# A change to a kernel

A Trainium2 kernel in raw Bass. Each change is traced through the code before it is run; then its result is given, and at the end why.

## The inputs

From the reference program:

~~~python
kernel_name = 'mk_adj_ffn_d1_adj_r2_e188a3'
~~~

The reference program's inputs, by name, type and shape:

~~~text
x: float32 [3327, 128]
adj: float32 [3327, 3327]
L0_gnn_gat_W: float32 [3, 128, 128]
L0_gnn_gat_a: float32 [3, 256, 1]
L0_gnn_edge_Wih: float32 [384, 128]
L0_gnn_edge_Whh: float32 [384, 128]
L0_gnn_edge_bih: float32 [384]
L0_gnn_edge_bhh: float32 [384]
L0_gnn_node_Wih: float32 [384, 128]
L0_gnn_node_Whh: float32 [384, 128]
L0_gnn_node_bih: float32 [384]
L0_gnn_node_bhh: float32 [384]
L0_ffn_gamma: float32 [128]
L0_ffn_beta: float32 [128]
L0_ffn_Wr: float32 [128, 8]
L0_ffn_br: float32 [8]
L0_ffn_W1: float32 [8, 128, 256]
L0_ffn_b1: float32 [8, 256]
L0_ffn_W2: float32 [8, 256, 128]
L0_ffn_b2: float32 [8, 128]
~~~

## The kernel

This version passes the check below. Parts that the changes do not touch are left out, as marked.

~~~python
from contextlib import ExitStack
import concourse.bass as bass
from concourse import mybir
import numpy as np
N = 3327
H = 128
HEADS = 3
TILES = -(-N // 128)
NP = TILES * 128
CHUNK = 512
FIRST = NP % CHUNK
CHUNKS = [(0, FIRST)] + [(c, CHUNK) for c in range(FIRST, NP, CHUNK)]
QUADS = [(t, min(t + 4, TILES)) for t in range(0, TILES, 4)]
NQ = len(QUADS)
THIRDS = ((0, 8), (8, 16), (16, TILES))
SLOT = 8
# ... lines 17 to 27 left out
SCORES = 2 * HEADS
# ... lines 29 to 33 left out
LEVELS = 14
LH = HEADS * LEVELS
# ... lines 36 to 42 left out
def host_constants():
    ident = np.eye(128, dtype=np.float32)
    sum_parts = np.zeros((128, 32), np.float32)
# ... lines 46 to 50 left out
    level_at = np.tile(-(np.arange(LH) % LEVELS + 0.5), (128, 1)).astype(np.float32)
    level_sum = np.zeros((128, LH), np.float32)
# ... lines 53 to 63 left out
        self.engine, self.semaphore, self.value = engine, semaphore, 0
    def done(self, instruction):
        instruction.then_inc(self.semaphore, 1)
        self.value = self.value + 1
        self.engine.wait_ge(self.semaphore, self.value)
# ... lines 69 to 91 left out
    def after(self, semaphore, who, name, back=0):
# ... lines 93 to 103 left out
def graph_layer_kernel(nc, x, x_t, adj_rows, adj_cols, diag, ident_in, sum_parts_in, level_at_in,
                       level_sum_in, pick_expert_in, iota_in, gat_w, gat_w_t, gat_a, edge_wih_t, edge_whh_t, edge_bih,
# ... lines 106 to 113 left out
    with ctx:
        def sb(name, shape, dt=f32):
            return ctx.enter_context(nc.sbuf_tensor(name, shape, dt))
        def sem(name):
            return ctx.enter_context(nc.semaphore(name))
        psum = ctx.enter_context(nc.psum_tensor("psum", [128, 8 * 512], f32))
        bank = [psum[:, b * 512:(b + 1) * 512] for b in range(8)]
        h = sb("h", [128, TILES, HE])
        h_t = sb("h_t", [128, NP])
        support = sb("support", [128, NP])
        big = sb("big", [128, TILES * CHUNK])
        rows = sb("rows", [128, 2 * HEADS, NP])
        rowbuf, heads = rows[:, 0:HEADS, :], rows[:, HEADS:2 * HEADS, :]
        work = sb("work", [128, 12 * CHUNK])
        node_w = sb("node_w", [128, 2, 3 * H])
        u_parts = sb("u_parts", [128, TILES, 2 * UW], bf16)
        ident = sb("ident", [128, 128])
        off_diag = sb("off_diag", [128, 128])
        zero_bf = sb("zero_bf", [128, 2], bf16)
        bn = sb("bn", [128, TILES, 6])
        stats = sb("stats", [128, 6, TILES])
# ... lines 135 to 141 stand in the diff
        levels = sb("levels", [128, LH])
        ends = sb("ends", [32, 2, len(CHUNKS)])
        end_all = sb("end_all", [32, 2])
        end_row = sb("end_row", [32, 2, 8])
        end_bc = sb("end_bc", [128, 2, 8])
        span = sb("span", [128, HEADS])
        width = sb("width", [128, 3])
        beyond = sb("beyond", [1, 2, HEADS])
        denom = sb("denom", [128, HEADS, TILES])
        inv_denom = sb("inv_denom", [128, HEADS, TILES])
        row_max = sb("row_max", [128, 3])
        table_out = sb("table_out", [128, 1])
        by_row = sb("by_row", [HEADS * TILES, 3, 128])
        sum_parts = sb("sum_parts", [128, 32])
        att_vec = sb("att_vec", [128, HEADS, 2])
        w_att = sb("w_att", [128, SCORES])
        flag_f = sb("flag_f", [1, 2])
        flag = sb("flag", [1, 1], i32)
        first_rows = node_w[:, :, :].rearrange("p k f -> p (k f)").rearrange("p (i n) -> p i n", i=HEADS)
        h_feat = h[:, :, 0:H]
        x_nodes = support[:, :].rearrange("p (t f) -> p t f", f=H)
        gat_wt_sb = heads[:, 1, 0:HEADS * H].rearrange("p (i f) -> p i f", i=HEADS)
        NU = TILES * SCORES
        u_all = heads[:, 2, 0:NU].rearrange("p (t i s) -> p t i s", i=HEADS, s=2)
        u_f32 = heads[:, 2, NU:2 * NU].rearrange("p (t i s) -> p t i s", i=HEADS, s=2)
        u_part = heads[:, 2, 2 * NU:3 * NU].bitcast(bf16)[:, 0:NU]\
            .rearrange("p (t i s) -> p t i s", i=HEADS, s=2)
        mask_main = rows[:, :, :].rearrange("p i n -> p (i n)").bitcast(fp8).rearrange("p (t n) -> p t n", n=NP)
        mask_tail = work[:, 4480:6144].bitcast(fp8).rearrange("p (t n) -> p t n", n=NP)
        MAIN = 2 * HEADS * 4
        minus = work[:, 0:1024].bitcast(fp8).rearrange("p (b t c) -> p b t c", b=2, t=4)
        scaled = work[0:32, 1024:2048].rearrange("p (b c) -> p b c", b=2)
        score_parts = work[:, 2048:2560]
        scores = work[0:32, 2560:3584].rearrange("p (b c) -> p b c", b=2)
        HALF = PREP * LH
        apart_by = [work[:, k * HALF:(k + 1) * HALF].rearrange("p (t i b) -> p t i b", i=HEADS, b=LEVELS)
                    for k in range(2)]
        inside = [work[:, k * HALF:(k + 1) * HALF].rearrange("p (t i b) -> p t i b", i=HEADS, b=LEVELS)
                  for k in range(2, 4)]
# ... lines 181 to 186 stand in the diff
        masked = [big[:, (2 + i) * NP:(3 + i) * NP] for i in range(2)]
        edge_mask = row[1]
        masked_minus = work[:, 0:NP]
        RING = 2 * SLOT + 2
        ring = big[:, 0:RING * CHUNK].rearrange("p (t c) -> p t c", t=RING)
        wadj = big[:, RING * CHUNK:(RING + 2 * HEADS) * CHUNK].rearrange("p (b i c) -> p b i c", b=2, i=HEADS)
        wexp = work[:, :].rearrange("p (b i c) -> p b i c", b=SLOTS, i=HEADS)
# ... lines 194 to 200 left out
        (x_feat, xn, w1_f, w2_f) = carve(
            big[:, 0:RING * CHUNK + 2 * HEADS * CHUNK], [NP, NP, E * HID, E * HID])
        (wih_n, whh_n) = (node_w[:, k, :] for k in range(2))
        (wih_e, whh_e) = carve(big[:, (RING + 2 * HEADS) * CHUNK:], [3 * H] * 2)
# ... lines 205 to 208 left out
        (diag_bc, gates_t, gates_half, pick_f) = carve(
            rowbuf.rearrange("p i n -> p (i n)"), [NP, NP, NP // 2, E * 128 // 2])
        gates_bf = gates_half.bitcast(bf16)
        pick_bf = pick_f.bitcast(bf16).rearrange("p (e c) -> p e c", e=E)
        (gw_f, bias_in_f, bias_f, gamma_sb, beta_sb, wr_sb, br_bc, b1_f, b2_sb, iota) = carve(
            u_parts[:, :, :].rearrange("p t c -> p (t c)").bitcast(f32),
            [HEADS * H, 12, 6, 1, 1, E, E, E * HALVES, H, E])
# ... lines 216 to 219 left out
        gru_tmp = work[:, 0:2 * 7 * BLOCK].rearrange("p (b k n) -> p b k n", b=2, k=7)
        x_nm = heads[:, 2, :].rearrange("p (t f) -> p t f", f=H)
        RW = TILES * E
        (logit, rest, hot1, hot2, spare_f, gate, gbf_f, gparts_f, small_f) = carve(
            work[:, 0:4096], [RW] * 6 + [RW // 2, STAT * RW, 6 * TILES])
        logit, rest, hot1, hot2, picked, gate = (
            v.rearrange("p (t e) -> p t e", e=E) for v in (logit, rest, hot1, hot2, spare_f, gate))
        gbf = gbf_f.bitcast(bf16).rearrange("p (t e) -> p t e", e=E)
        gparts = gparts_f.rearrange("p (t q e) -> p t q e", q=STAT, e=E)
        first, second, where, gap, w_first, w_second = (small_f[:, k * TILES:(k + 1) * TILES] for k in range(6))
        act_f = work[:, 4096:4096 + 4 * BLOCK]
        act_h = act_f.rearrange("p (b a n) -> p b a n", b=2, a=HALVES)
# ... lines 232 to 237 stand in the diff
        var_ready, root_ready = sem("var_ready"), sem("root_ready")
        v_psum, v_ready, u_clear, u_psum, u_ready = (sem(n) for n in (
            "v_psum", "v_ready", "u_clear", "u_psum", "u_ready"))
        a_in = [sem(f"a_in{i}") for i in range(3)]
        a_clear, a_mask, a_used, a_kept = (sem(f"a_{n}") for n in ("clear", "mask", "used", "kept"))
        e_used, e_kept = sem("e_used"), sem("e_kept")
        s_psum, s_scaled, s_ready, s_stored = sem("s_psum"), sem("s_scaled"), sem("s_ready"), [sem("s_stored0"), sem("s_stored1")]
        c_psum, c_ready, f_ready = sem("c_psum"), sem("c_ready"), sem("f_ready")
        ends_ready, ends_psum = sem("ends_ready"), sem("ends_psum")
        r_in_signed, r_free_signed = sem("r_in_signed"), sem("r_free_signed")
        r_max, r_exp, r_order = sem("r_max"), sem("r_exp"), sem("r_order")
        by_levels, by_signed = sem("by_levels"), sem("by_signed")
        x_ready, p_ready, w_ready, l_done, l_copied, t_psum, t_free, z_ready, z_exp = (sem(n) for n in (
            "x_ready", "p_ready", "w_ready", "l_done", "l_copied", "t_psum", "t_free", "z_ready", "z_exp"))
        q_ready = sem("q_ready")
        rows_done = sem("rows_done")
        k_ready, k_psum, k_rows, k_stored = (sem(f"k_{n}") for n in ("ready", "psum", "rows", "stored"))
        k_in = [sem(f"k_in{i}") for i in range(3)]
        k_first = sem("k_first")
        d_stored, d_in = sem("d_stored"), [sem("d_in0"), sem("d_in1")]
        g_in = [sem(f"g_in{i}") for i in range(3)]
        g_y, g_e, g_w, g_mm, g_kept = (sem(f"g_{n}") for n in ("y", "e", "w", "mm", "kept"))
        g_clear, g_relu, g_order_dve = (sem(f"g_{n}") for n in ("clear", "relu", "order_dve"))
        early_in, pick_in, pick_ready, late_in, t_ready = (sem(n) for n in (
            "early_in", "pick_in", "pick_ready", "late_in", "t_ready"))
        biases_in = sem("biases_in")
        dense_in = sem("dense_in")
        by_pe, by_act, by_dve, dense_order = sem("by_pe"), sem("by_act"), sem("by_dve"), sem("dense_order")
        n_turned, n_normed, n_back, n_input = (sem(f"n_{n}") for n in ("turned", "normed", "back", "input"))
        l_psum, l_gap, l_weights, l_parts, l_turned, l_gates, l_rows = (
            sem(f"l_{n}") for n in ("psum", "gap", "weights", "parts", "turned", "gates", "rows"))
        m_hid, m_gate, m_act, m_prod, m_used, m_out = (
            sem(f"m_{n}") for n in ("hid", "gate", "act", "prod", "used", "out"))
        m_stored = [sem("m_stored0"), sem("m_stored1")]
        dve_waits, pool_waits = sem("dve_waits"), sem("pool_waits")
        NCH = len(CHUNKS)
        EARLY_LOADS = 10
        parities = range(2)
        GROUPS = [(q, range(4 * q, min(4 * q + 4, TILES))) for q in range(-(-TILES // 4))]
        def row_of(c, i):
            c0, w = CHUNKS[c]
            return first_rows[:, i, :] if c == 0 else rowbuf[:, i, c0:c0 + w]
# ... lines 280 to 285 stand in the diff
            yield THIRDS[2][0] + SLOT, TILES, 2 * SLOT
# ... lines 287 to 312 stand in the diff
            store_scores(NCH - 1)
            def load_third(c, third, to, used, credit, loaded):
                c0, w = CHUNKS[c]
                t0, t1 = THIRDS[third]
                n = 3 * c + third
                if n >= 2:
                    sp.wait_ge(used, TILES * ((n - 2) // 3) + THIRDS[(n - 2) % 3][1] + credit)
                for a, b, at in ((t0, t0 + SLOT, n % 2 * SLOT), (t0 + SLOT, t1, 2 * SLOT)):
                    if a < b:
                        sp.dma_start(to[:, at:at + b - a, 0:w], adj_cols[a * 128:b * 128, c0:c0 + w]
# ... lines 323 to 325 left out
            sp.wait_ge(e_used, TILES * NCH)
            with sp.If(signed > 0):
                for b in parities:
                    sp.wait_ge(s_stored[b], 16 * ((NCH + 1 - b) // 2))
# ... lines 330 to 346 left out
            sp.wait_ge(l_done, NCH)
# ... lines 348 to 353 left out
            for k, src in enumerate((edge_bih, edge_bhh, node_bih, node_bhh)):
                sp.dma_start(bias_in[:, k, :], src.rearrange("(a p) -> p a", p=128),
                             allow_slow_non_contiguous=True).then_inc(biases_in, 16)
            for dst, src in early:
                sp.dma_start(dst, src, allow_slow_non_contiguous=True).then_inc(early_in, 16)
# ... lines 359 to 361 left out
            for c, (c0, w) in enumerate(CHUNKS):
                for third, (t0, t1) in enumerate(THIRDS):
# ... lines 364 to 367 left out
                    if n == 2:
# ... lines 369 to 375 left out
                        to_all(k_in[1], 0, rowbuf, CHUNKS[1][0], CHUNKS[2][0])
                    if n == 3:
                        sp.wait_ge(d_stored, 16)
                        to_all(d_in[0], HEADS, heads, 0, CHUNKS[1][0])
                        to_all(k_in[2], 0, rowbuf, CHUNKS[2][0], NP)
                    if n == 4:
                        to_all(d_in[1], HEADS, heads, CHUNKS[1][0], NP)
                    if n == 5:
                        for dst, src in ((wih_e, edge_wih_t), (whh_e, edge_whh_t), (wih_n, node_wih_t),
                                         (whh_n, node_whh_t)):
                            sp.dma_start(dst, src).then_inc(early_in, 16)
            sp.wait_ge(g_w, TILES * NCH + SLOTS)
            for dst, src in ((x_feat, x_t), (diag_bc, diag.partition_broadcast(128))):
                sp.dma_start(dst, src).then_inc(late_in, 16)
            sp.wait_ge(g_mm, TILES * NCH + FREE)
# ... lines 391 to 401 left out
        def _(pool):
            order = InOrder(pool, pool_order)
            nc.gpsimd.memset(zero_bf[:, :], 0.0).then_inc(consts, 1)
            nc.gpsimd.memset(ones[:, :], 1.0).then_inc(consts, 1)
# ... lines 406 to 410 left out
            def clear_diagonal(c, t, tile):
                c0, w = CHUNKS[c]
                if c0 <= t * 128 < c0 + w:
                    crossed = tile[:, t * 128 - c0:t * 128 - c0 + 128]
                    order.done(nc.gpsimd.affine_select(
                        out=crossed, in_=crossed, compare_op=ALU.not_equal, fill=0.0, base=0,
                        pattern=[[-1, 128]], channel_multiplier=1))
            pool.wait_ge(consts, 4)
# ... lines 419 to 426 stand in the diff
                    at = (3 * c + third) % 2 * SLOT
                    pool.wait_ge(g_in[third], (32 if third == 2 else 16) * (c + 1))
                    for t in range(t0, t1):
                        clear_diagonal(c, t, ring[:, at + t - t0 if t < t0 + SLOT else SLOT + t - t0, :])
                    nc.gpsimd.nop().then_inc(g_clear, 1)
            pool.wait_ge(pick_in, 16)
            nc.gpsimd.tensor_copy(pick_bf[0:32, :, :], pick32[0:32, :, :]).then_inc(pick_ready, 1)
        @block.scalar
        def _(act):
            def root(k):
                act.wait_ge(var_ready, k + 1)
                nc.scalar.activation(stats[:, 1, :], stats[:, 0, :], ACT.Sqrt).then_inc(root_ready, 1)
            def load_table(function):
                nc.scalar.activation(table_out[:, :], zero_bf[:, 0:1], function)
            root(0)
# ... lines 442 to 447 stand in the diff
                c0, w = CHUNKS[c]
                act.wait_ge(e_used, TILES * (c + 1))
                nc.scalar.activation(support[:, c0:c0 + w], bank[2 + c % 2][:, 0:w], ACT.Copy).then_inc(e_kept, 1)
            for c, (c0, w) in enumerate(CHUNKS):
                act.wait_ge(a_used, NQ * (c + 1))
                nc.scalar.activation(score_parts[:, 0:w], bank[c % 2][:, 0:w], ACT.Copy).then_inc(a_kept, 1)
                if c < NCH - 1:
# ... lines 455 to 491 left out
            def spread(c):
                nt = CHUNKS[c][1] // 128
# ... lines 494 to 496 left out
            def level_sums_kept():
                for c, (c0, w) in enumerate(CHUNKS):
# ... lines 499 to 509 left out
            LAST = HEADS - 1
            def exponentials_signed():
                for c, (c0, w) in enumerate(CHUNKS):
                    if c < len(k_in):
                        act.wait_ge(k_in[c], 16)
                    for first, end in ((0, SLOT), (SLOT, TILES)):
                        with act.Fori(0, end - first) as t:
                            act.wait_ge(g_y, t + (TILES * c + first + 1))
                            place = wexp[:, 0:2, :, 0:w].rearrange("p b i c -> p (b i) c")
                            nc.scalar.activation(place, place, ACT.Exp, scale=-1.0).then_inc(g_e, 1)
                        if c == 0 and first == 0:
                            keep_rows()
            def exponentials_plain():
                for c, (c0, w) in enumerate(CHUNKS):
                    def tile(t, k):
                        n = TILES * c
                        slot = (n + k) % SLOTS
                        place = wexp[:, slot, LAST, 0:w]
                        act.wait_ge(g_w, t + (n + 1))
                        nc.scalar.activation(place, row_of(c, LAST), ACT.Relu,
                                             bias=h[:, bass.ds(t, 1), H + SCORES + LAST]).then_inc(g_relu, 1)
# ... lines 531 to 534 left out
                        nc.scalar.activation(place, place, ACT.Exp, bias=shift[:, 0:1], scale=-1.0).then_inc(g_e, 1)
# ... lines 536 to 603 left out
        def _(dve):
            order = InOrder(dve, dve_order)
            roots = []
            def normalise(source, out, done, wait_for, twice=False):
                for q, tiles in GROUPS:
                    wait_for(q)
                    for t in tiles:
                        last = nc.vector.bn_stats(bn[:, t, :], source(t))
                order.done(last)
                mean, inv, value, spare, variance, again = (stats[:, k, :] for k in (2, 1, 0, 3, 4, 5))
                nc.vector.tensor_tensor(mean, bn[:, :, 1], bn[:, :, 4], ALU.add)
                order.done(nc.vector.tensor_tensor(variance, bn[:, :, 2], bn[:, :, 5], ALU.add))
                nc.vector.tensor_tensor(spare, bn[:, :, 1], bn[:, :, 4], ALU.subtract)
                order.done(nc.vector.tensor_scalar(variance, variance, 1.0 / H, None, ALU.mult))
                order.done(nc.vector.tensor_tensor(spare, spare, spare, ALU.mult))
                nc.vector.tensor_scalar(mean, mean, 0.5, None, ALU.mult)
                order.done(nc.vector.scalar_tensor_tensor(out=variance, in0=spare, scalar=0.25, in1=variance,
                                                          op0=ALU.mult, op1=ALU.add))
                def inverse_root():
                    nc.vector.tensor_scalar(value, variance, EPS, None, ALU.add).then_inc(var_ready, 1)
                    roots.append(1)
                    dve.wait_ge(root_ready, len(roots))
                    order.done(nc.vector.reciprocal(inv, inv))
                    order.done(nc.vector.tensor_tensor(spare, inv, inv, ALU.mult))
                    order.done(nc.vector.tensor_tensor(spare, spare, value, ALU.mult))
                    order.done(nc.vector.tensor_scalar(spare, spare, -0.5, 1.5, ALU.mult, ALU.add))
                    order.done(nc.vector.tensor_tensor(inv, inv, spare, ALU.mult))
                inverse_root()
                if twice:
                    order.done(nc.vector.tensor_tensor(variance, variance, inv, ALU.mult))
                    nc.vector.tensor_copy(again, inv)
                    order.done(nc.vector.tensor_tensor(variance, variance, inv, ALU.mult))
                    inverse_root()
                    order.done(nc.vector.tensor_tensor(inv, inv, again, ALU.mult))
                for q, tiles in GROUPS:
                    for t in tiles:
                        last = nc.vector.tensor_scalar(out[:, t, :], source(t), mean[:, t:t + 1], inv[:, t:t + 1],
# ... lines 641 to 653 stand in the diff
                    for m in range(2):
                        at = UW * m + 1 + SCORES * q + HEADS * s
                        nc.vector.tensor_copy(u_parts[:, :, at:at + HEADS], u_part[:, :, :, s ^ m])
                order.done(nc.vector.tensor_copy(u_f32, u_part))
                if q < STAT - 1:
                    order.done(nc.vector.tensor_tensor(u_all, u_all, u_f32, ALU.subtract))
            nc.vector.nop().then_inc(u_ready, 1)
            def make_scores(c):
                c0, w = CHUNKS[c]
# ... lines 663 to 669 left out
                for k, kind in enumerate((ALU.max, ALU.min)):
                    order.done(nc.vector.tensor_reduce(ends[:, k, c:c + 1], scores[:, c % 2, 0:w], AX.X, kind))
            for c, (c0, w) in enumerate(CHUNKS):
                for g, (t0, t1) in enumerate(QUADS):
                    n = NQ * c + g
                    dve.wait_ge(a_clear, 3 * c + min(t0 // SLOT, 2) + 1)
                    if n >= 2:
                        dve.wait_ge(a_used, n - 1)
# ... lines 678 to 685 stand in the diff
            make_scores(NCH - 1)
            for k, kind in enumerate((ALU.max, ALU.min)):
                order.done(nc.vector.tensor_reduce(end_all[:, k:k + 1], ends[:, k, :], AX.X, kind))
            nc.vector.tensor_tensor(end_row[:, :, :], end_all[:, :].unsqueeze(2).broadcast_to([32, 2, 8]),
                                    ident[0:32, 0:8].unsqueeze(1).broadcast_to([32, 2, 8]), ALU.mult)\
                .then_inc(ends_ready, 1)
            dve.wait_ge(ends_psum, 1)
# ... lines 693 to 698 left out
            nc.vector.tensor_scalar(beyond[:, 0, :], end_bc[0:1, 0, 1:1 + HEADS], LARGEST, None, ALU.is_gt)
            nc.vector.tensor_scalar(beyond[:, 1, :], end_bc[0:1, 1, 1:1 + HEADS], -LARGEST, None, ALU.is_lt)
            order.done(nc.vector.tensor_reduce(spare, span[:, :], AX.X, ALU.max))
            order.done(nc.vector.tensor_scalar(step, spare, (1.0 + 1e-6) / LEVELS, None, ALU.mult))
            nc.vector.tensor_reduce(flag_f[:, 0:1], beyond[:, :, :].rearrange("p k i -> p (k i)"), AX.X, ALU.max)
            order.done(nc.vector.tensor_scalar(flag_f[:, 1:2], step[0:1, :], WIDEST, None, ALU.is_gt))
            order.done(nc.vector.tensor_tensor(flag_f[:, 0:1], flag_f[:, 0:1], flag_f[:, 1:2], ALU.add))
            order.done(nc.vector.tensor_tensor(flag_f[:, 0:1], flag_f[:, 0:1], end_bc[0:1, 0, 0:1], ALU.add))
            nc.vector.tensor_copy(flag[:, :], flag_f[:, 0:1]).then_inc(f_ready, 1)
            nc.vector.tensor_scalar(lowest, step, -0.5, SHIFT - 1.0, ALU.mult, ALU.add)
            order.done(nc.vector.scalar_tensor_tensor(
                out=levels_by, in0=level_at[:, :].rearrange("p (i b) -> p i b", i=HEADS), scalar=step,
                in1=end_bc[:, 0, 1:1 + HEADS].unsqueeze(2).broadcast_to([128, HEADS, LEVELS]),
                op0=ALU.mult, op1=ALU.add))
            order.done(nc.vector.tensor_scalar(levels[:, :], levels[:, :], ROUND + SHIFT, ROUND, ALU.add, ALU.subtract))
            dve.wait_ge(f_ready, 1)
            signed = dve.value_load(flag[0:1, 0:1])
            def scores_by_node():
                dve.wait_ge(c_psum, NCH)
                by_node = bank[7][:, 0:NU].rearrange("p (t r) -> p t r", r=SCORES)
                nc.vector.tensor_copy(h[:, :, H:H + SCORES], by_node)
                order.done(nc.vector.tensor_scalar(h[:, :, H + SCORES:HE], by_node[:, :, 0:HEADS], -1.0, None, ALU.mult))
            levels_order, signed_order = InOrder(dve, by_levels), InOrder(dve, by_signed)
            def level_weights():
                for b in parities:
                    dve.wait_ge(s_stored[b], 16 * ((NCH + 1 - b) // 2))
                shape = [128, PREP, HEADS, LEVELS]
                def distances(k):
                    at = h[:, PREP * k:PREP * (k + 1), H:H + HEADS].unsqueeze(3).broadcast_to(shape)
                    levels_order.done(nc.vector.tensor_tensor(apart_by[k], levels_by.unsqueeze(1).broadcast_to(shape), at,
# ... lines 729 to 749 left out
            def sums_of(c):
# ... lines 751 to 754 left out
                t0 = CHUNKS[c][0] // 128
                return shape, sums, here, t0, t0 + nt
            def row_tops(c):
                shape, sums, here, t0, t1 = sums_of(c)
# ... lines 759 to 763 left out
                if c == 0:
                    nc.vector.tensor_copy(top_first[:, :, :], top[:, :, t0:t1]).then_inc(k_ready, 1)
                nc.vector.tensor_tensor(here, here, tops.unsqueeze(3).broadcast_to(shape), ALU.subtract)\
                    .then_inc(z_ready, 1)
            def row_sums(c):
                shape, sums, here, t0, t1 = sums_of(c)
# ... lines 770 to 784 left out
            def maxima_signed():
# ... lines 786 to 788 left out
                for head in range(HEADS):
                    dve.wait_ge(q_ready, 32 * (head + 1))
                    with dve.Fori(0, TILES // 2) as p:
                        for b in parities:
# ... lines 793 to 796 left out
                            nc.vector.tensor_tensor(crossed, crossed, off_diag[:, :], ALU.mult).then_inc(step, 1)
# ... lines 798 to 803 left out
                            nc.vector.tensor_tensor_reduce(
                                out=masked[b], in0=edge_mask, in1=rowbuf[:, 0, :], scale=1.0, scalar=LOWEST,
                                op0=ALU.add, op1=ALU.max, accum_out=row_max[:, 0:1]).then_inc(step, 1)
# ... lines 807 to 811 left out
                            nc.vector.tensor_tensor_reduce(
                                out=masked_minus, in0=edge_mask, in1=rowbuf[:, 1, :], scale=1.0, scalar=LOWEST,
                                op0=ALU.add, op1=ALU.max, accum_out=row_max[:, 1:2]).then_inc(step, 1)
# ... lines 815 to 829 left out
            def keep(c):
                c0, w = CHUNKS[c]
# ... lines 832 to 834 left out
                for i in range(HEADS):
                    nc.vector.tensor_tensor(heads[:, i, c0:c0 + w], heads[:, i, c0:c0 + w],
                                            bank[3 * (c % 2) + i][:, 0:w], ALU.mult).then_inc(g_kept, 1)
            def products_signed():
                nc.vector.nop().then_inc(g_w, SLOTS)
                for c, (c0, w) in enumerate(CHUNKS):
                    if c < len(k_in):
                        dve.wait_ge(k_in[c], 16)
                    for first, end, at in stretches(c):
                        dve.wait_ge(g_clear, 3 * c + min(first // SLOT, 2) + 1)
                        with dve.Fori(0, end - first) as p:
# ... lines 846 to 861 left out
                            nc.vector.tensor_tensor(wadj[:, 0, :, 0:w], wadj[:, 0, :, 0:w],
                                                    wadj[:, 1, :, 0:w], ALU.add).then_inc(g_w, 1)
                    keep(c)
            def products_plain():
                nc.vector.nop().then_inc(g_w, SLOTS)
                def distance(c, t, k):
                    c0, w = CHUNKS[c]
# ... lines 869 to 874 left out
                def product(c, t, k, place):
                    c0, w = CHUNKS[c]
# ... lines 877 to 879 left out
                    nc.vector.tensor_tensor(wadj[:, k % 2, :, 0:w], wexp[:, (n + k) % SLOTS, :, 0:w],
                                            ring[:, bass.ds(place, 1), 0:w].broadcast_to([128, HEADS, w]),
                                            ALU.mult).then_inc(g_w, 1)
                dve.wait_ge(k_in[0], 16)
                distance(0, 0, 0)
                for c in range(NCH):
                    for first, end, at in stretches(c):
                        if c > 0 and first == SLOT:
                            keep(c - 1)
                        dve.wait_ge(g_clear, 3 * c + min(first // SLOT, 2) + 1)
# ... lines 890 to 953 left out
            def spread_out(value):
                return value.unsqueeze(2).broadcast_to(wide)
            def largest(values, best, hot):
                order.done(nc.vector.tensor_reduce(best, values, AX.X, ALU.max))
                order.done(nc.vector.tensor_tensor(picked, values, spread_out(best), ALU.is_equal))
                order.done(nc.vector.tensor_tensor(picked, picked, codes, ALU.mult))
# ... lines 960 to 962 left out
            order.done(nc.vector.tensor_tensor(logit, bank[7][:, 0:RW].rearrange("p (t e) -> p t e", e=E),
                                               br_bc.unsqueeze(1).broadcast_to(wide), ALU.add))
            largest(logit, first, hot1)
            order.done(nc.vector.scalar_tensor_tensor(out=rest, in0=hot1, scalar=LOWEST, in1=logit, op0=ALU.mult,
                                                      op1=ALU.add))
# ... lines 968 to 970 left out
            nc.vector.tensor_tensor(hot1, hot1, spread_out(w_first), ALU.mult)
            order.done(nc.vector.tensor_tensor(hot2, hot2, spread_out(w_second), ALU.mult))
            order.done(nc.vector.tensor_tensor(gate, hot1, hot2, ALU.add))
# ... lines 974 to 979 left out
            for q, tiles in GROUPS:
                w = len(tiles) * 128
                dve.wait_ge(l_gates, q + 1)
                nc.vector.tensor_copy(gates_t[0:GROWS, q * 512:q * 512 + w],
                                      gates_bf[0:GROWS, q * 512:q * 512 + w])\
                    .then_inc(l_rows, 1 if q < len(GROUPS) - 1 else BLOCKS - q)
# ... lines 986 to 989 left out
            with dve.Fori(0, BLOCKS // 2) as gg:
                for gb in parities:
                    for e in range(E):
# ... lines 993 to 996 left out
                        nc.vector.tensor_tensor(
                            prod_h[:, b, :, :], act_h[:, b, :, :],
                            bank[4 + b][:, 0:BLOCK].unsqueeze(1).broadcast_to([128, HALVES, BLOCK]), ALU.mult)\
                            .then_inc(m_prod, 1)
                    dve.wait_ge(m_used, 2 * E * gg + (E * (gb + 1) + FREE))
                    dve.wait_ge(m_stored[gb], 16 * gg + 16)
                    nc.vector.tensor_tensor(y_sb[:, gb, :], bank[6 + gb][:, 0:BLOCK],
                                            x_feat[:, bass.ds((2 * gg + gb) * BLOCK, BLOCK)], ALU.add)\
# ... lines 1005 to 1034 stand in the diff
                if c >= 1:
                    pe.wait_ge(s_ready, c)
                nc.tensor.matmul(bank[4][0:32, 0:w], sum_parts[:, :], score_parts[:, 0:w], start=True,
                                 stop=True).then_inc(s_psum, 1)
            def turn_scores(c):
                c0, w = CHUNKS[c]
                pe.wait_ge(s_ready, c + 1)
                for t in range(c0 // 128, (c0 + w) // 128):
                    at = t * 128 - c0
                    last = nc.tensor.matmul(bank[7][:, t * SCORES:(t + 1) * SCORES], scores[:, c % 2, at:at + 128],
                                            ident[0:32, 1:1 + SCORES], start=True, stop=True)
                last.then_inc(c_psum, 1)
            def count_masks(c, g):
                w = CHUNKS[c][1]
                t0, t1 = QUADS[g]
                n = NQ * c + g
                if g == 0 and c >= 2:
                    pe.wait_ge(a_kept, c - 1)
                pe.wait_ge(a_mask, n + 1)
                for m in range(2):
                    for j in range(t1 - t0):
                        moving = mask_of(t0 + j, c) if m == 0 else minus[:, n % 2, j, 0:w]
                        last = nc.tensor.matmul(
                            bank[c % 2][UW * j:UW * (j + 1), 0:w], u_parts[:, t0 + j, UW * m:UW * (m + 1)], moving,
                            start=g == 0 and m == 0, stop=m == 1 and t0 + j + 4 >= TILES)
                last.then_inc(a_used, 1)
            def sum_neighbours(c, g):
                w = CHUNKS[c][1]
# ... lines 1063 to 1075 stand in the diff
                    if c >= 1 and g == 1:
                        add_scores(c - 1)
                if c >= 1:
                    turn_scores(c - 1)
            count_masks(LATE, 0)
            add_scores(LATE - 1)
            count_masks(LATE, 1)
            sum_neighbours(LATE, 0)
            count_masks(LATE, 2)
            turn_scores(LATE - 1)
            count_masks(LATE, 3)
            sum_neighbours(LATE, 1)
            count_masks(LATE, 4)
            count_masks(LATE, 5)
            sum_neighbours(LATE, 2)
            count_masks(LATE, 6)
            sum_neighbours(LATE, 3)
            add_scores(LATE)
# ... lines 1094 to 1100 stand in the diff
            pe.wait_ge(f_ready, 1)
            signed = pe.value_load(flag[0:1, 0:1])
            def turn_first():
                pe.wait_ge(k_ready, 1)
                nc.tensor.transpose(bank[5][0:HEADS * FIRST // 128, 0:128],
                                    top_first[:, :, :].rearrange("p i t -> p (i t)"), ident[:, :]).then_inc(k_psum, 1)
            def turn_rows():
                pe.wait_ge(k_ready, 2)
                for k, rows_by in enumerate((top, inv_denom)):
                    nc.tensor.transpose(bank[5 - k][0:HEADS * TILES, 0:128],
                                        rows_by[:, :, :].rearrange("p i t -> p (i t)"), ident[:, :]).then_inc(k_psum, 1)
            def sum_levels(c):
                w = CHUNKS[c][1]
# ... lines 1114 to 1122 left out
            def turn_sums(c):
                c0, w = CHUNKS[c]
                pe.wait_ge(l_copied, c + 1)
                if c == 0:
                    pe.wait_ge(e_kept, NCH - 1)
                if c >= 2:
                    pe.wait_ge(t_free, c - 1)
                for k in range(w // 128):
                    last = nc.tensor.matmul(bank[3 + c % 2][:, LH * k:LH * (k + 1)],
                                            level_sums[0:STAT * LH, c % 2, 128 * k:128 * (k + 1)],
                                            level_sum[0:STAT * LH, :], start=True, stop=True)
                last.then_inc(t_psum, 1)
            def sum_heads(v):
                for c, (c0, w) in enumerate(CHUNKS):
                    if c == 0:
                        pe.wait_ge(e_kept, NCH)
# ... lines 1139 to 1145 left out
                    for t in range(TILES):
                        pe.wait_ge(g_w, TILES * c + t + 1 + SLOTS)
                        for i in range(HEADS):
                            done = nc.tensor.matmul(sums[i], h[:, t, 0:H], wadj[:, t % 2 if v == "plain" else 0, i, 0:w],
# ... lines 1150 to 1153 left out
            with pe.If(signed > 0):
                nc.tensor.nop().then_inc(l_done, NCH)
                turn_first()
                sum_heads("signed")
            with pe.Else():
# ... lines 1159 to 1165 left out
                pe.wait_ge(t_free, NCH)
                sum_heads("plain")
            nc.tensor.nop().then_inc(by_pe, START)
            pe.wait_ge(g_kept, HEADS * (NCH - 1))
            pe.wait_ge(early_in, 16 * (EARLY_LOADS + 4))
            with pe.Fori(0, BLOCKS // 2) as gg:
                for b in parities:
# ... lines 1173 to 1189 left out
                    pe.wait_ge(g_kept, HEADS * NCH)
# ... lines 1191 to 1207 left out
            for q in range(len(GROUPS) + 1):
                if q < len(GROUPS):
                    tiles = GROUPS[q][1]
# ... lines 1211 to 1266 left out
def kernel(**inputs):
# ... lines 1268 to 1274 left out
    rows = np.zeros((NP, NP), adj.dtype)
    rows[:N, :N] = adj
    ident, sum_parts, level_at, level_sum, pick_expert, iota = host_constants()
# ... lines 1278 to 1302 left out
~~~

## The check

Each version is built for the chip and then run in the instruction-level simulator with its race detector on. The run must end, and the outputs must be finite and agree with the reference within bounds. A version can fail by a data race, a semaphore race, a deadlock, NaN or inf, wrong values, a read of memory that it has not written, or a refusal by the build. The simulator fills memory that was never written with NaN and refuses most reads of bytes that still belong to an earlier tile. The race detector takes semaphore waits and drains, with what follows from them, as order. Queue order serves between TensorE's matmuls and transposes, except in the row-tile case below; on another engine it does not order a compute instruction's write after an earlier compute instruction's read, whatever the distance. It also counts as data races, when nothing orders them, two engines on one PSUM bank and 32-partition quadrant, reads included; two matmuls from different row tiles of one tiling mode into one bank and quadrant; and two Pool instructions in which different Q7 cores both read or both write the same 16 partitions, the cores being counted from each operand's start partition. A wait on an engine's compute instruction covers its earlier compute instructions. Most reads of SBUF or PSUM bytes last written under another tensor's name are refused, padding included.

## Change 1, to the kernel above

~~~diff
--- before.py
+++ after.py
@@ -135,7 +135,7 @@
         neg_max = sb("neg_max", [128, HEADS, TILES])
         top = sb("top", [128, HEADS, TILES])
         top_first = sb("top_first", [128, HEADS, FIRST // 128])
-        ones = sb("ones", [32, 128])
+        ones = sb("ones", [128, 128])
         shift = sb("shift", [128, 1])
         level_at = sb("level_at", [128, LH])
         level_sum = sb("level_sum", [128, LH])
@@ -181,6 +181,8 @@
         weights = [work[:, 3584:4416].bitcast(bf16).rearrange("p (t q) -> p t q", t=PREP),
                    u_parts[:, :, :].rearrange("p t c -> p (t c)").rearrange("p (t q) -> p t q", t=PREP)]
         cols = big[:, :].rearrange("p (t c) -> p t c", t=TILES)
+        first_main = rows[:, :, :].rearrange("p i n -> p (i n)").rearrange("p (t c) -> p t c", c=NP // 4)
+        first_tail = work[:, 4480:6144].rearrange("p (t c) -> p t c", c=NP // 4)
         level_sums = big[:, 24 * CHUNK:26 * CHUNK].rearrange("p (b c) -> p b c", b=2)
         found = big[:, 23 * CHUNK:23 * CHUNK + 8 * LH].rearrange("p (b f) -> p b f", b=2)
         row = [heads[:, 2, :], big[:, 0:NP]]
@@ -232,6 +234,8 @@
         prod_h = heads[:, 0, 0:4 * BLOCK].rearrange("p (b a n) -> p b a n", b=2, a=HALVES)
         y_sb = heads[:, 1, 0:2 * BLOCK].rearrange("p (b n) -> p b n", b=2)
         x_in = [sem("x_in0"), sem("x_in1")]
+        xt_in = [sem("xt_in0"), sem("xt_in1")]
+        ident_in_sem, a_in_tail, w_mean = sem("ident_in"), sem("a_in_tail"), sem("w_mean")
         small_in, gatw_in, consts = sem("small_in"), sem("gatw_in"), sem("consts")
         dve_order, pool_order, act_order = sem("dve_order"), sem("pool_order"), sem("act_order")
         h_ready, ht_psum, ht_ready = sem("h_ready"), sem("ht_psum"), sem("ht_ready")
@@ -280,6 +284,13 @@
         def mask_of(t, c):
             c0, w = CHUNKS[c]
             return mask_main[:, t, c0:c0 + w] if t < MAIN else mask_tail[:, t - MAIN, c0:c0 + w]
+        def cols_of(c, t0, t1):
+            w = CHUNKS[c][1]
+            if c > 0:
+                return cols[:, t0:t1, 0:w]
+            if t0 < MAIN:
+                return first_main[:, t0:t1, NP // 4 - w:NP // 4]
+            return first_tail[:, t0 - MAIN:t1 - MAIN, NP // 4 - w:NP // 4]
         def stretches(c):
             for third, (t0, t1) in enumerate(THIRDS):
                 yield t0, t0 + SLOT, (3 * c + third) % 2 * SLOT
@@ -287,26 +298,33 @@
         block = ctx.enter_context(nc.Block())
         @block.sync
         def _(sp):
-            for k, (t0, t1) in enumerate(((0, 8), (8, TILES))):
-                sp.dma_start(x_nodes[:, t0:t1, :], x[t0 * 128:t1 * 128, :].rearrange("(t p) f -> p t f", p=128))\
-                    .then_inc(x_in[k], 16)
-            for dst, src in ((ident[:, :], ident_in), (sum_parts[:, :], sum_parts_in),
-                             (level_at[:, :], level_at_in), (level_sum[:, :], level_sum_in)):
-                sp.dma_start(dst, src).then_inc(small_in, 16)
             sp.dma_start(gat_wt_sb, gat_w_t.rearrange("i p f -> p i f")).then_inc(gatw_in, 16)
             for i in range(HEADS):
                 sp.dma_start(att_vec[:, i, :], gat_a[i].rearrange("(s p) o -> p (s o)", p=128),
                              allow_slow_non_contiguous=True).then_inc(gatw_in, 16)
+            for k, (t0, t1) in enumerate(((0, 8), (8, TILES))):
+                sp.dma_start(x_nodes[:, t0:t1, :], x[t0 * 128:t1 * 128, :].rearrange("(t p) f -> p t f", p=128))\
+                    .then_inc(x_in[k], 16)
+            for k, (t0, t1) in enumerate(((0, 12), (12, TILES))):
+                sp.dma_start(h_t[:, t0 * 128:t1 * 128], x_t[:, t0 * 128:t1 * 128]).then_inc(xt_in[k], 16)
+            sp.dma_start(ident[:, :], ident_in).then_inc(ident_in_sem, 16)
             def store_scores(c):
                 c0, w = CHUNKS[c]
                 sp.wait_ge(s_ready, c + 1)
                 sp.dma_start(scores_dram[:, c0:c0 + w], scores[1:1 + SCORES, c % 2, 0:w]).then_inc(s_stored[c % 2], 16)
             for c, (c0, w) in enumerate(CHUNKS):
                 for part, (t0, t1) in enumerate(THIRDS):
-                    if c > 0:
+                    if c > 1:
                         sp.wait_ge(e_used, TILES * (c - 1) + t1)
-                    src = adj_cols[t0 * 128:t1 * 128, c0:c0 + w].rearrange("(t p) c -> p t c", p=128)
-                    sp.dma_start(cols[:, t0:t1, 0:w], src).then_inc(a_in[part], 16)
+                    for a, b in ((t0, min(t1, MAIN)), (max(t0, MAIN), t1)) if c == 0 else ((t0, t1),):
+                        if a < b:
+                            sp.dma_start(cols_of(c, a, b), adj_cols[a * 128:b * 128, c0:c0 + w]
+                                         .rearrange("(t p) c -> p t c", p=128))\
+                                .then_inc(a_in[part] if b <= MAIN or c > 0 else a_in_tail, 16)
+                if c == 0:
+                    for dst, src in ((sum_parts[:, :], sum_parts_in), (level_at[:, :], level_at_in),
+                                     (level_sum[:, :], level_sum_in)):
+                        sp.dma_start(dst, src).then_inc(small_in, 16)
                 if c >= 2:
                     store_scores(c - 2)
             store_scores(NCH - 2)
@@ -419,8 +437,10 @@
             for c in range(NCH):
                 for part, (t0, t1) in enumerate(THIRDS):
                     pool.wait_ge(a_in[part], 16 * (c + 1))
+                    if c == 0 and t1 > MAIN:
+                        pool.wait_ge(a_in_tail, 16)
                     for t in range(t0, t1):
-                        clear_diagonal(c, t, cols[:, t, :])
+                        clear_diagonal(c, t, cols_of(c, t, t + 1).squeeze(1))
                     nc.gpsimd.nop().then_inc(a_clear, 1)
             for c in range(NCH):
                 for third, (t0, t1) in enumerate(THIRDS):
@@ -442,6 +462,8 @@
             for q in range(-(-TILES // 4)):
                 n = min(4, TILES - 4 * q) * 128
                 act.wait_ge(ht_psum, q + 1)
+                if q == 0:
+                    act.wait_ge(u_psum, 1)
                 nc.scalar.activation(h_t[:, q * 512:q * 512 + n], bank[q % 2][:, 0:n], ACT.Copy)\
                     .then_inc(ht_ready, 1)
             def keep_support(c):
@@ -641,13 +663,19 @@
                                                        ALU.subtract, ALU.mult)
                     last.then_inc(done, 1)
             nc.vector.memset(u_parts[:, :, :], 0.0).then_inc(u_clear, 1)
-            normalise(lambda t: x_nodes[:, t, :], h_feat, h_ready, lambda q: dve.wait_ge(x_in[q >= 2], 16))
             dve.wait_ge(v_psum, 1)
             nc.vector.tensor_copy(w_att[:, :], bank[2][:, 0:SCORES]).then_inc(v_ready, 1)
+            dve.wait_ge(v_ready, 1)
+            dve.wait_ge(w_mean, 1)
+            nc.vector.scalar_tensor_tensor(out=w_att[:, :], in0=bank[4][:, 0:SCORES], scalar=-1.0 / H, in1=w_att[:, :],
+                                           op0=ALU.mult, op1=ALU.add).then_inc(v_ready, 1)
+            normalise(lambda t: x_nodes[:, t, :], h_feat, h_ready, lambda q: dve.wait_ge(x_in[q >= 2], 16))
             dve.wait_ge(u_clear, 1)
             order.done(nc.vector.memset(u_parts[:, :, UW:UW + 1], 1.0))
             dve.wait_ge(u_psum, 1)
-            order.done(nc.vector.tensor_copy(heads[:, 2, 0:NU], bank[3][:, 0:NU]))
+            order.done(nc.vector.tensor_tensor(heads[:, 2, 0:NU].rearrange("p (t r) -> p t r", r=SCORES),
+                                               bank[3][:, 0:NU].rearrange("p (t r) -> p t r", r=SCORES),
+                                               stats[:, 1, :].unsqueeze(2).broadcast_to([128, TILES, SCORES]), ALU.mult))
             for q in range(STAT):
                 order.done(nc.vector.tensor_copy(u_part, u_all))
                 for s in range(2):
@@ -678,8 +706,8 @@
                     if c == 0 and g == 0:
                         dve.wait_ge(u_ready, 1)
                     place = mask_main[:, t0:t1, c0:c0 + w] if t0 < MAIN else mask_tail[:, :, c0:c0 + w]
-                    nc.vector.tensor_scalar(place, cols[:, t0:t1, 0:w], 0.0, None, ALU.is_gt, saturate=False)
-                    nc.vector.tensor_scalar(minus[:, n % 2, 0:t1 - t0, 0:w], cols[:, t0:t1, 0:w], 0.0, None,
+                    nc.vector.tensor_scalar(place, cols_of(c, t0, t1), 0.0, None, ALU.is_gt, saturate=False)
+                    nc.vector.tensor_scalar(minus[:, n % 2, 0:t1 - t0, 0:w], cols_of(c, t0, t1), 0.0, None,
                                             ALU.is_lt, saturate=False).then_inc(a_mask, 1)
                     if c >= 1 and g == 3:
                         make_scores(c - 1)
@@ -1005,30 +1033,31 @@
                         .then_inc(m_out, 1)
         @block.tensor
         def _(pe):
-            pe.wait_ge(small_in, 64)
             pe.wait_ge(consts, 4)
             pe.wait_ge(gatw_in, 16 * (1 + HEADS))
             for i in range(HEADS):
                 last = nc.tensor.matmul(bank[2][:, 2 * i:2 * i + 2], gat_wt_sb[:, i, :], att_vec[:, i, :],
                                         start=True, stop=True)
             last.then_inc(v_psum, 1)
-            for q in range(len(GROUPS) + 1):
-                if q < len(GROUPS):
-                    pe.wait_ge(h_ready, q + 1)
-                    if q >= 2:
-                        pe.wait_ge(ht_ready, q - 1)
-                    for t in GROUPS[q][1]:
-                        last = nc.tensor.transpose(bank[q % 2][:, t % 4 * 128:(t % 4 + 1) * 128], h[:, t, 0:H],
-                                                   ident[:, :])
-                    last.then_inc(ht_psum, 1)
-                if q == 1:
-                    pe.wait_ge(v_ready, 1)
-                if q >= 1:
-                    pe.wait_ge(ht_ready, q)
-                    for t in GROUPS[q - 1][1]:
-                        last = nc.tensor.matmul(bank[3][:, t * SCORES:(t + 1) * SCORES],
-                                                h_t[:, t * 128:(t + 1) * 128], w_att[:, :], start=True, stop=True)
+            pe.wait_ge(v_ready, 1)
+            nc.tensor.matmul(bank[4][:, 0:SCORES], ones[:, :], w_att[:, :], start=True, stop=True).then_inc(w_mean, 1)
+            pe.wait_ge(v_ready, 2)
+            for t in range(TILES):
+                if t % 12 == 0 and t < 24:
+                    pe.wait_ge(xt_in[t // 12], 16)
+                last = nc.tensor.matmul(bank[3][:, t * SCORES:(t + 1) * SCORES], h_t[:, t * 128:(t + 1) * 128],
+                                        w_att[:, :], start=True, stop=True)
             last.then_inc(u_psum, 1)
+            pe.wait_ge(ident_in_sem, 16)
+            for q, tiles in GROUPS:
+                pe.wait_ge(h_ready, q + 1)
+                if q >= 2:
+                    pe.wait_ge(ht_ready, q - 1)
+                for t in tiles:
+                    last = nc.tensor.transpose(bank[q % 2][:, t % 4 * 128:(t % 4 + 1) * 128], h[:, t, 0:H],
+                                               ident[:, :])
+                last.then_inc(ht_psum, 1)
+            pe.wait_ge(small_in, 48)
             def add_scores(c):
                 c0, w = CHUNKS[c]
                 pe.wait_ge(a_kept, c + 1)
@@ -1063,13 +1092,18 @@
                 t0, t1 = QUADS[g]
                 if g == 0 and c >= 2:
                     pe.wait_ge(e_kept, c - 1)
+                pe.wait_ge(a_clear, 3 * c + min(t0 // SLOT, 2) + 1)
                 for t in range(t0, t1):
-                    last = nc.tensor.matmul(bank[2 + c % 2][:, 0:w], h[:, t, 0:H], cols[:, t, 0:w],
+                    last = nc.tensor.matmul(bank[2 + c % 2][:, 0:w], h[:, t, 0:H], cols_of(c, t, t + 1).squeeze(1),
                                             start=t == 0, stop=t == TILES - 1)
                 last.then_inc(e_used, t1 - t0)
+            LATE = NCH - 1
+            for g in range(NQ):
+                sum_neighbours(0, g)
             pe.wait_ge(u_ready, 1)
-            LATE = NCH - 1
-            for c in range(LATE):
+            for g in range(NQ):
+                count_masks(0, g)
+            for c in range(1, LATE):
                 for g in range(NQ):
                     count_masks(c, g)
                     sum_neighbours(c, g)
@@ -1094,7 +1128,7 @@
             sum_neighbours(LATE, 4)
             turn_scores(LATE)
             pe.wait_ge(ends_ready, 1)
-            nc.tensor.matmul(bank[5][:, 0:16], ones[:, :], end_row[:, :, :].rearrange("p k r -> p (k r)"), start=True,
+            nc.tensor.matmul(bank[5][:, 0:16], ones[0:32, :], end_row[:, :, :].rearrange("p k r -> p (k r)"), start=True,
                              stop=True).then_inc(ends_psum, 1)
             sum_neighbours(LATE, 5)
             sum_neighbours(LATE, 6)
~~~

### Trace

**Step 1. Hunks in order.**
- `ones` grows from [32,128] to [128,128].
- `first_main` and `first_tail` are fp32 views over `rows` and `work[:, 4480:6144]`, with 832 floats per tile.
- New semaphores: `xt_in[0..1]`, `ident_in_sem`, `a_in_tail`, `w_mean`.
- `cols_of(c, t0, t1)` puts chunk 0 in the new views and later chunks in `cols` (in `big`).
- SP reorders its loads, adds `x_t` into `h_t`, changes `if c > 0` to `if c > 1` before the column loads, splits chunk 0's last third, and moves three small loads after chunk 0.
- Pool waits on `a_in_tail` and clears through `cols_of`.
- ACT waits `u_psum` before its first write to `h_t`.
- DVE corrects `w_att` from bank 4, moves `normalise` later, and multiplies bank 3 by `stats[:, 1, :]`. Masks read `cols_of`.
- PE: mean matmul into bank 4, scores from `h_t` into bank 3, then the transposes. Chunk 0's neighbour sums run before its mask counts, with a new `a_clear` wait. The ends matmul takes `ones[0:32, :]`.

**Step 2. Constants.** N=3327 gives TILES=26, NP=3328, FIRST=256. CHUNKS are (0,256), (256,512), ..., (2816,512), so NCH=7 and NQ=7. MAIN = 2*3*4 = 24.

**Step 3. Do the new views overlap live bytes?** `rows` has 6*3328 = 19968 floats = 24*832, and 1664 = 2*832. Chunk 0 columns of tile t sit at floats 832t+576 to 832t+832, which are mask bytes 2304 to 3328. `gat_wt_sb` starts at float 13312 = 16*832 and has 384 floats, below 576. `u_all`, `u_f32` and `u_part` start at 16640 = 20*832 and end at offset 468, also below 576. Chunk 0 masks take bytes 0 to 256. The first mask write over the columns is chunk 5 (bytes 2304 to 2816). DVE gets there only after `dve.wait_ge(a_used, n - 1)` with n=35, and those counts follow `sum_neighbours(0, g)` on PE. The tail views start at work 5056 and 5888, clear of `scores`, which end at 3584. The layout holds.

**Step 4. Are the `w_att` changes correct and ordered?** Each output is inv*(x·w − mean*sum(w)), and mean*sum(w) equals x·(sum(w)/H) summed over features. `ones` with K=128 gives sum(w) on every partition, and scalar −1/H is applied. PE waits `v_ready` 1, DVE waits `v_ready` 1 and `w_mean` 1 before rewriting, and PE waits `v_ready` 2. The in-place write is ordered. Each DVE op has one PSUM tensor input, which is legal. `stats[:, 1, :]` is `inv`, finished by `order.done`. `ones` is covered by `pe.wait_ge(consts, 4)`.

**Step 5. `h_t` reuse.** PE waits `xt_in[0]` at t=0 and `xt_in[1]` at t=12, each with a single DMA. ACT overwrites `h_t` only after `act.wait_ge(u_psum, 1)`. That closes both the read and the DMA write.

**Step 6. Column loads on SP, by hand.** For c=0: part 0 gives (0,8) on `a_in[0]`; part 1 gives (8,16) on `a_in[1]`; part 2 gives (16,24) on `a_in[2]` and (24,26) on `a_in_tail`. Three small loads follow. `if c >= 2` skips the store. For c=1 the guard `if c > 1` is false, so (0,8), (8,16), (16,26) are issued at once on `a_in[0]`, `a_in[1]`, `a_in[2]`. No wait lies between chunk 0's and chunk 1's loads.

Can Pool's first `pool.wait_ge(a_in[part], 16 * (c + 1))`, value 16, be met by the wrong increments? Two DMAs of 16 each on `a_in[0]` can be in flight. The Trainium skill's DMA page says completion is not FIFO per issuing engine, and that two in-flight DMAs sharing one semaphore let a wait pass before the earlier one has fully landed. Formerly `e_used >= t1` held chunk 1's load until chunk 0's tiles were consumed, past Pool's wait. Nothing printed replaces that. Chunk 1 writes different bytes, so the destination is safe, but the semaphore is not. The same holds for `a_in[1]` and `a_in[2]`. Pool's wait at 16 is ambiguous on every schedule.

For c=2 the wait is `e_used >= 26 + t1`, behind `sum_neighbours(1, g)`, hence behind `a_clear` for chunk 1 and its wait at 32. Only the c=0/c=1 pair is open.

**Step 7. Is slot reuse in `cols` safe?** Chunk 2 overwrites chunk 1 after `sum_neighbours(1, g)`. That follows `count_masks(1, g)` on PE, which waits `a_mask`, so the DVE readers are finished.

**Step 8. Waits removed with the old PE loop.** The old trip q=7 did `pe.wait_ge(ht_ready, 7)`. Now the last trip q=6 waits only `ht_ready` 5. ACT's copies for q=5 (bank 1) and q=6 (bank 0) may still be reading. `sum_neighbours(0, g)` writes bank 2, whose DVE read is closed by `v_ready`. `count_masks(0, 0)` then writes bank 0. Its waits are `a_mask` 1 (DVE), with `u_ready` and `a_clear` before it. DVE reaches these through `u_psum`, now signalled before any transpose, and no printed DVE or Pool wait there follows ACT's q=6 copy. `count_masks` waits for `a_kept` only for c>=2. So PE's write of bank 0 and ACT's q=6 read are unordered: a data race, met later than step 6. Bank 1 at chunk 1 has the same gap for q=5.

**Step 9. Can anything hang?** `h_ready` comes from `normalise`, which now needs `w_mean`. PE issues that after `v_ready` 1, which DVE gives before waiting. `root(0)` on ACT depends only on `var_ready`. DVE at n=2 wants `a_used` 1, which PE gives after chunk 0's sums, needing `a_clear` 3 from Pool. No cycle appears.

**Step 10. Weighing.** Two faults stand. The earlier is Pool's wait on `a_in[0] >= 16` with two unordered DMAs feeding that semaphore, present on every schedule. The bank 0 conflict at `count_masks(0, 0)` follows after normalisation, transposes and chunk 0 sums. The forecast is a semaphore race first, with a data race as the alternative.

Verdict before the run: it fails with a semaphore race (chance of passing: 4 in 100).

### Result

The version failed with a semaphore race.

~~~text
SemaphoreRace: Pool (I-311) waits for semaphore $123 a_in0 >= 16, which can be met by SP (I-61) (incremented it to 16) and also by SP (I-68) (incremented it to 32): on hardware the wait may pass after either.
~~~

## Trying a fix

Step 6 found this: I-311 is Pool's wait on $123 `a_in0` for chunk 0, I-61 and I-68 the SP loads of chunks 0 and 1. Chunk 0 needs its own semaphores. The bank 0 and 1 gap of step 8 is mended as well.

~~~diff
--- before.py
+++ after.py
@@ -243,5 +243,5 @@
         v_psum, v_ready, u_clear, u_psum, u_ready = (sem(n) for n in (
             "v_psum", "v_ready", "u_clear", "u_psum", "u_ready"))
-        a_in = [sem(f"a_in{i}") for i in range(3)]
+        a_in = [sem(f"a_in{i}") for i in range(6)]
         a_clear, a_mask, a_used, a_kept = (sem(f"a_{n}") for n in ("clear", "mask", "used", "kept"))
         e_used, e_kept = sem("e_used"), sem("e_kept")
@@ -321,5 +321,5 @@
                             sp.dma_start(cols_of(c, a, b), adj_cols[a * 128:b * 128, c0:c0 + w]
                                          .rearrange("(t p) c -> p t c", p=128))\
-                                .then_inc(a_in[part] if b <= MAIN or c > 0 else a_in_tail, 16)
+                                .then_inc(a_in[part if c > 0 else 3 + part] if b <= MAIN or c > 0 else a_in_tail, 16)
                 if c == 0:
                     for dst, src in ((sum_parts[:, :], sum_parts_in), (level_at[:, :], level_at_in),
@@ -437,5 +437,5 @@
             for c in range(NCH):
                 for part, (t0, t1) in enumerate(THIRDS):
-                    pool.wait_ge(a_in[part], 16 * (c + 1))
+                    pool.wait_ge(a_in[part if c > 0 else 3 + part], 16 * max(c, 1))
                     if c == 0 and t1 > MAIN:
                         pool.wait_ge(a_in_tail, 16)
@@ -1102,4 +1102,5 @@
                 sum_neighbours(0, g)
             pe.wait_ge(u_ready, 1)
+            pe.wait_ge(ht_ready, len(GROUPS))
             for g in range(NQ):
                 count_masks(0, g)
~~~

Chunk 0 now counts on `a_in[3]` to `a_in[5]`; chunk 1 is the first count of `a_in[0]` to `a_in[2]`, and chunk 2 adds only after `e_used` shows Pool past its wait. `ht_ready` 7 closes ACT's reads of banks 0 and 1 and waits on nothing later. Risks are three more semaphores and left-out lines that may still expect `small_in` 64 or a 32-row `ones`. A pass is likely. Chance of passing: 83 in 100.

The patched version passed the check.

The run confirms that the patched version passes, though it was not run on a chip. It cures the fault: all column loads are still issued as early, and chunk 0 has its own counts. The given-up overlap is small: `count_masks(0, 0)` now waits for ACT's last copy out of bank 0. That added wait was not tested alone. The left-out lines named as a risk did no harm.

## Why change 1 failed

The deciding rule is in the message, and the Trainium skill's DMA page agrees: DMAs need not complete in issue order, and two in flight on one semaphore can fill a count early. Before the change, `if c > 0` held chunk 1's load at `e_used` >= t1, which lay behind Pool's wait. A chip could be harmed: Pool could clear a diagonal that the load later overwrites, or PE could read bytes not landed (not run).

The trace in hindsight. The forecast was right, and by the real cause. Step 6 decided it. The result settles that step for `a_in0`; `a_in1` and `a_in2` follow from the same lines but are not named.

Step 8's second fault is likely real, but no run showed it: the message names only the semaphore race. The patched version does not have it: `pe.wait_ge(ht_ready, len(GROUPS))` waits for 7 before `count_masks(0, 0)`. Step 9's finding of no cycle is borne out for the patched version, which ran to the end with that wait added; the failing version's own freedom from deadlock stays unrun.

To carry over. When a change removes the wait that held back a repeat DMA load, check whether the earlier load's semaphore is shared: a new destination protects the bytes, but not a count that both loads raise. Such a count, when waited for at the earlier load's value, is safe only where the later load's increment is ordered after the wait, or after the increments that the wait counts. When a PE loop is split, list the last-trip waits that went with it.
